# A change to a kernel

A Trainium2 kernel in raw Bass. Each change is traced through the code before it is run; then its result is given, and at the end why.

## The inputs

The reference program's inputs, by name, type and shape:

~~~text
L0_attn_x: float32 [1, 4096, 256]
L0_attn_w_in: float32 [512, 256]
L0_attn_b_in: float32 [512]
L0_attn_A: float32 [256, 64]
L0_attn_Bm: float32 [256, 64]
L0_attn_Cm: float32 [256, 64]
L0_attn_Dv: float32 [256]
L0_attn_w_out: float32 [256, 256]
L0_attn_b_out: float32 [256]
L0_attn_g_norm: float32 [256]
L0_ffn_wg: float32 [256, 8]
L0_ffn_w1: float32 [8, 256, 1024]
L0_ffn_b1: float32 [8, 1024]
L0_ffn_w2: float32 [8, 1024, 256]
L0_ffn_b2: float32 [8, 256]
L1_attn_Wq_down: float32 [256, 1024]
L1_attn_Wk_down: float32 [256, 1024]
L1_attn_Wv_down: float32 [256, 1024]
L1_attn_Wq_up_c: float32 [64, 8]
L1_attn_Wq_up_e: float32 [64, 8]
L1_attn_Wk_up_c: float32 [64, 8]
L1_attn_Wk_up_e: float32 [64, 8]
L1_attn_Wv_up: float32 [64, 16]
L1_attn_Wc: float32 [256, 256]
L1_ffn_input_ids: int32 [2, 128]
L1_ffn_gate_w: float32 [16, 256]
L1_ffn_gate_b: float32 [16]
L1_ffn_w13: float32 [16, 256, 256]
L1_ffn_w2: float32 [16, 256, 128]
L1_ffn_w13_s: float32 [256, 256]
L1_ffn_w2_s: float32 [256, 128]
~~~

## The kernel

This version passes the check below. Parts that the changes do not touch are left out, as marked.

~~~python
from contextlib import ExitStack
import concourse.bass as bass
from concourse import mybir
P = 128
ACT = mybir.ActivationFunctionType
ALU = mybir.AluOpType
AX = mybir.AxisListType
F32 = mybir.dt.float32
BF16 = mybir.dt.bfloat16
U32 = mybir.dt.uint32
F32R = mybir.dt.float32r
T = 4096
D = 256
DH = D // P
TS = 2
TP = T // TS
NS = 64
# ... lines 18 to 29 stand in the diff
CAP = K_MOE * ((T + E_MOE - 1) // E_MOE)
SLOTS = E_MOE * CAP
RMS_EPS = 1e-6
LN_EPS = 1e-5
HIGH, LOW = 0, 1
SPLIT = ((HIGH, HIGH), (LOW, HIGH), (HIGH, LOW))
class Parts:
    pass
class Steps:
    def __init__(self, sem, base=0):
        self.sem, self.base, self.n = sem, base, 0
    def link(self, eng, ins):
        self.n += 1
        ins.then_inc(self.sem, 1)
        eng.wait_ge(self.sem, self.base + self.n)
def project_in(nc, k, a):
    with ExitStack() as ctx:
        sb, sem = k.sbuf(ctx), k.stage_sem
        xT = sb("xsT", [P, DH, TP])
        sq = sb("xsq", [P, 2, DH, CH])
        rms = sb("rms", [P, 2, CH])
        sig = sb("gate_sig", [P, 2, CH])
# ... lines 52 to 69 stand in the diff
                sp.dma_start(xT[:, :, c * CH:(c + 1) * CH],
                             a["xs_T"].rearrange("(h p) t -> p h t", p=P)[:, :, c * CH:(c + 1) * CH]).then_inc(x_in[c], 16)
                if c == 0:
                    sp.dma_start(g[:, :], a["g_norm"].rearrange("(h p) -> p h", p=P),
                                 allow_slow_non_contiguous=True).then_inc(gb_in, 16)
# ... lines 75 to 109 stand in the diff
                dve.wait_ge(x_in[c], 16)
                if c >= 2:
                    dve.wait_ge(meansq, c - 1)
                dve.tensor_tensor(sq[:, c % 2, :, :], xT[:, :, cols], xT[:, :, cols], ALU.mult).then_inc(squares, 1)
            for c in range(NC):
                cols = slice(c * CH, (c + 1) * CH)
                dve.wait_ge(root, c + 1)
                dve.reciprocal(rms[:, c % 2, :], rms[:, c % 2, :]).then_inc(inv_ready, 1)
                dve.wait_ge(inv_ready, c + 1)
# ... lines 119 to 135 stand in the diff
            pe.wait_ge(const_ready, 5)
            for c in range(NC):
                pe.wait_ge(squares, c + 1)
                for h in range(DH):
# ... lines 140 to 334 stand in the diff
        block = loc.enter_context(nc.Block())
        @block.sync
        def _(sp):
            sp.dma_start(k.xpT[:, :, WARM:WARM + TP], a["x_proj"].rearrange("(h p) t -> p h t", p=P)).then_inc(back, 16)
            sp.wait_ge(back, 16)
def scan_steps(nc, k, a):
    U = 8
    with ExitStack() as ctx:
        sb, sem = k.sbuf(ctx), k.stage_sem
        h = sb("seq_h", [P, 2, DH, NS])
        ha = sb("seq_ha", [P, 2, DH, NS])
        u = sb("seq_u", [P, 2, DH, NS])
        junk = sb("seq_junk", [P, NS])
        xs = sb("seq_x", [P, DH, U])
        ys = sb("seq_y", [P, DH, U])
        zeroed, x_slab, ha_ready, u_ready, h_ready, y_ready, y_saved = (sem("seq_" + n) for n in (
            "zeroed", "x_slab", "ha_ready", "u_ready", "h_ready", "y_ready", "y_saved"))
        block = ctx.enter_context(nc.Block())
# ... lines 353 to 385 left out
        def _(act):
            with act.Fori(0, TP // U) as i:
                for t in range(U):
                    act.wait_ge(u_ready, i * U + t + 1)
                    act.activation(h[:, t % 2, :, :], u[:, t % 2, :, :], ACT.Tanh).then_inc(h_ready, 1)
# ... lines 391 to 395 left out
LNG = 4
class Norm:
# ... lines 398 to 402 left out
        added, aggregated, _, _, _ = k.ln_sems
# ... lines 404 to 409 left out
    def root(self, act, g):
        k = self.k
        _, aggregated, root, _, _ = k.ln_sems
        act.wait_ge(aggregated, NT // LNG * self.turn + g + 1)
        act.activation(k.rstd[:, g * LNG:(g + 1) * LNG], k.moments[:, g * LNG:(g + 1) * LNG, 1], ACT.Sqrt,
                       bias=k.eps[:, 1:2]).then_inc(root, 1)
    def apply(self, dve, g):
        k = self.k
        _, _, root, inv, normed = k.ln_sems
        dve.wait_ge(root, NT // LNG * self.turn + g + 1)
        dve.reciprocal(k.rstd[:, g * LNG:(g + 1) * LNG], k.rstd[:, g * LNG:(g + 1) * LNG]).then_inc(inv, 1)
        dve.wait_ge(inv, NT // LNG * self.turn + g + 1)
        for n in range(g * LNG, (g + 1) * LNG):
            last = dve.tensor_scalar(k.stream[:, n, :], k.stream[:, n, :], k.moments[:, n, 0:1], k.rstd[:, n:n + 1],
                                     ALU.subtract, ALU.mult)
        last.then_inc(normed, 1)
    def wait(self, eng, g):
        eng.wait_ge(self.k.ln_sems[4], NT // LNG * self.turn + g + 1)
NG_LN = NT // LNG
def project_out(nc, k, a, fold):
    norm = Norm(k)
    assert CH == LNG * P
    with ExitStack() as ctx:
        sb, sem = k.sbuf(ctx), k.stage_sem
        w = sb("w_out_sb", [P, DH, D])
        bo = sb("b_out_sb", [P, D])
        wg = sb("wg_sb", [P, DH, E_MOE])
# ... lines 437 to 466 stand in the diff
        def _(dve):
            NC = TP // CH
            for c in range(NC):
                cols = slice(c * CH, (c + 1) * CH)
                for h in range(DH):
                    dve.tensor_tensor(k.gateT[:, h, cols], k.xpT[:, h, WARM + c * CH:WARM + (c + 1) * CH],
                                      k.gateT[:, h, cols], ALU.mult).then_inc(z_ready, 1)
            for i in range(NPAIR):
                if i * 2 % LNG == 0:
                    dve.wait_ge(biased, i * 2 // LNG + 1)
                dve.wait_ge(projected, i + 1)
                pair = k.stream[:, 2 * i:2 * i + 2, :]
                dve.tensor_tensor(pair, pair, ps[:, i % 4, 0:D].unsqueeze(1).to_broadcast([P, 2, D]), ALU.add).then_inc(added, 1)
# ... lines 480 to 550 left out
        block = loc.enter_context(nc.Block())
        @block.gpsimd
        def _(pool):
            pool.iota(iota_i[:, :], pattern=[[1, 16]], base=0, channel_multiplier=0).then_inc(made, 1)
            pool.memset(k.before[:, :], 1.0).then_inc(tri, 1)
            pool.wait_ge(tri, 1)
            pool.affine_select(out=k.before[:, :], in_=k.before[:, :], compare_op=ALU.is_ge, fill=0.0,
                               base=-1, pattern=[[1, P]], channel_multiplier=-1).then_inc(tri, 1)
        @block.vector
        def _(dve):
            dve.wait_ge(made, 1)
            dve.tensor_copy(k.iota[:, :], iota_i[:, :]).then_inc(made, 1)
def route_tokens(nc, k, a, fold):
    with ExitStack() as ctx:
        sb, sem = k.sbuf(ctx), k.stage_sem
# ... lines 566 to 574 left out
        slot = sb("route_slot", [P, K_MOE, NT])
# ... lines 576 to 579 left out
        ps = k.psum
        block = ctx.enter_context(nc.Block())
        @block.sync
        def _(sp):
            fold["store"](sp)
        @block.gpsimd
        def _(pool):
            fold["lows"](pool)
        @block.tensor
        def _(pe):
            fold["tensor"](pe)
            pe.wait_ge(step, 4)
            pe.matmul(ps[:, 6, 0:2 * P], k.before[:, :], pairs[:, :, :, :], start=True, stop=True)
            pe.matmul(ps[:, 5, 0:2 * P], k.ones[:, :], pairs[:, :, :, :], start=True, stop=True).then_inc(prefixed, 1)
        @block.scalar
        def _(act):
            fold["scalar"](act)
            act.wait_ge(gap, 1)
            act.activation(k.gate[:, 1, :], k.gate[:, 0, :], ACT.Exp).then_inc(es, 1)
# ... lines 599 to 653 left out
def experts(nc, k, a):
    ST = CAP // P
    HT = HID // P
    G = CH // P
# ... lines 658 to 661 left out
        sb, sem = k.sbuf(ctx), k.stage_sem
# ... lines 663 to 671 left out
        b1 = sb("b1_sb", [P, E_MOE, HT])
        b2 = sb("b2_sb", [P, E_MOE, D])
        b1e = sb("b1_now", [P, HT])
        b_in, b1_ready, x_in, w1_in, w2_in, w1_high, w1_low, w2_high, w2_low = (sem("moe_" + n) for n in (
            "biases", "b1_ready", "x_in", "w1_in", "w2_in", "w1_high", "w1_low", "w2_high", "w2_low"))
        turned, x_high, x_low, hidden, relued, hid_high, hid_low, summed, saved, y_out, y_free = (sem("moe_" + n) for n in (
            "turned", "x_high", "x_low", "hidden", "relued", "hid_high", "hid_low", "summed", "saved", "y_out", "y_free"))
        ps = k.psum
        block = ctx.enter_context(nc.Block())
# ... lines 681 to 690 left out
            def load_x(e):
                sp.dma_start(xe[:, :, :], a["inbox"][bass.ds(e * CAP, CAP), :].rearrange("(s p) d -> p s d", p=P)).then_inc(x_in, 16)
# ... lines 693 to 830 left out
LAT = 64
NCH = T // CH
QT = CH // P
# ... lines 834 to 838 left out
    sb, sem = k.sbuf(ctx), k.sem
# ... lines 840 to 845 left out
    zeroed, down_in, up_in, folded, copied, turned, high, low = (sem("fold_" + n) for n in (
        "zeroed", "down_in", "up_in", "folded", "copied", "turned", "high", "low"))
    def load(sp):
        for w, src in enumerate((a["wq_down_T"], a["wk_down_T"], a["wv_down_T"])):
# ... lines 850 to 899 left out
def combine_and_project(nc, k, a):
    R = 12
    XR = 3
    NU = NCH * 2
    TURN, QKV = 2, 5
    PLAIN, ROT = 0, 1
    norm = Norm(k)
    with ExitStack() as ctx:
        sb, sem = k.sbuf(ctx), k.stage_sem
        xT = sb("x2_T", [P, 2, DH, XR * CH], F32R)
# ... lines 910 to 914 left out
        parts = sb("qk_split", [P, 2, 2, 2, CH], F32R)
        fetched = [sem(f"fetched{r}") for r in range(R)]
        first, added, turned, x_high, x_low = (sem("combine_" + n) for n in ("first", "added", "turned", "high", "low"))
# ... lines 918 to 920 left out
        projected, high, low = ([sem(f"qkv_{n}{r}") for r in (PLAIN, ROT)] for n in ("projected", "high", "low"))
        v_ones = sem("qkv_v_ones")
        stored = [[sem(f"qkv_stored{r}{b}") for b in (0, 1)] for r in (PLAIN, ROT)]
        ps = k.psum
        def columns(part, i):
            at = i % (2 * XR) * 2 * P
            return xT[:, part, :, at:at + 2 * P].rearrange("c h (p j) -> c h j p", j=2)
        def turn_bank(h):
            return ps[:, 7, h * 2 * P:(h + 1) * 2 * P].rearrange("c (j p) -> c j p", j=2)
        def bank(m, r, rot=0):
# ... lines 931 to 935 left out
        block = ctx.enter_context(nc.Block())
# ... lines 937 to 988 left out
            def project(out, weights, column, w, cols):
                for n, (wp, xp) in enumerate(SPLIT):
                    for h in range(DH):
                        last = pe.matmul(out, weights[:, wp, w, h, column:column + P], xT[:, xp, h, cols],
                                         start=(n == 0 and h == 0), stop=(n == 2 and h == DH - 1))
                return last
# ... lines 995 to 1077 left out
            def add(n, c):
                if c == 0:
                    dve.wait_ge(fetched[n % R], 32 * (n // R + 1))
                else:
                    dve.wait_ge(first, n + 1)
                dve.scalar_tensor_tensor(k.stream[:, n, :], got[:, n % R, c, :], k.gate[:, c, n:n + 1], k.stream[:, n, :],
                                         ALU.mult, ALU.add).then_inc(added if c else first, 1)
# ... lines 1085 to 1129 left out
MIDDLE = ((0, 7), (1, 6), (2, 5), (3, 4))
RISING = ((0, 1), (2, 3), (4, 5), (6, 7))
NPH = NH // 2
NSEG = NPH * len(MIDDLE)
SEGMENTS = RISING + (NPH - 2) * MIDDLE + RISING[::-1]
# ... lines 1135 to 1138 left out
S_BANKS = WIDE_S * RING_S
RING_ST = 7 - S_BANKS
# ... lines 1141 to 1145 left out
    rows = [(n, x, i, m) for n in range(NSEG) for x, qc in enumerate(SEGMENTS[n])
            for i in range(QT * qc, QT * qc + QT) for m in range(qc + 1)]
# ... lines 1148 to 1157 left out
    units, rows = attention_units()
# ... lines 1159 to 1163 left out
    pe, half, act, dve = 0, [0, 0], 0, 0
# ... lines 1165 to 1171 left out
        half[j] = begin + 30 + 0.42 * columns + (110 if diag else 0)
# ... lines 1173 to 1232 left out
        start, _, kind, x = min((c for c in can if c[0] <= soonest + SOON), key=lambda c: c[1])
# ... lines 1234 to 1268 left out
    units, rows = attention_units()
    plan_pe, plan_act, plan_dve, _ = attention_plan()
# ... lines 1271 to 1288 left out
        sb, sem = k.sbuf(ctx), k.stage_sem
# ... lines 1290 to 1303 left out
        consts, cleared, ones_in = (sem("at_" + n) for n in ("consts", "cleared", "ones_in"))
# ... lines 1305 to 1311 left out
        ps = k.psum
        block = ctx.enter_context(nc.Block())
# ... lines 1314 to 1551 left out
        sb, sem = k.sbuf(ctx), k.stage_sem
        wc = sb("wc_sb", [P, DH, D])
        loaded, projected, added = (sem("pa_" + n) for n in ("loaded", "projected", "added"))
        x_turned, high, low = (sem("x3_" + n) for n in ("turned", "high", "low"))
        ps = k.psum
        block = ctx.enter_context(nc.Block())
        @block.sync
        def _(sp):
            sp.dma_start(wc[:, :, :], a["wc"].rearrange("(h p) e -> p h e", p=P)).then_inc(loaded, 16)
# ... lines 1561 to 1585 left out
        def _(act):
            def turn(g):
                for i in range(g * PAIRS_LN, (g + 1) * PAIRS_LN):
                    act.wait_ge(x_turned, i + 1)
                    act.activation(xT[:, HIGH, :, i * 2 * P:(i + 1) * 2 * P],
                                   ps[:, 2 + i % 2, :].rearrange("c (h t) -> c h t", h=DH), ACT.Copy).then_inc(high, 1)
            for n in range(NT):
                if n % LNG == 2 and n // LNG >= 1:
                    norm.root(act, n // LNG - 1)
                if n % LNG == 3 and n // LNG >= 2:
                    turn(n // LNG - 2)
            norm.root(act, NG_LN - 1)
            turn(NG_LN - 2)
            turn(NG_LN - 1)
# ... lines 1600 to 1628 left out
        sb, sem = k.sbuf(ctx), k.stage_sem
# ... lines 1630 to 1642 left out
        loaded, logits, scored, step = (sem("we_" + n) for n in ("loaded", "logits", "scored", "step"))
        ps = k.psum
        block = ctx.enter_context(nc.Block())
        @block.sync
        def _(sp):
            sp.dma_start(wg[:, :, :], a["gate_w_T"].rearrange("(h p) e -> p h e", p=P)).then_inc(loaded, 16)
            sp.dma_start(gb[:, :], a["gate_b"].partition_broadcast(P)).then_inc(loaded, 16)
# ... lines 1650 to 1665 left out
        def _(act):
            act.wait_ge(loaded, 32)
            act.activation(wg_part[:, HIGH, :, :], wg[:, :, :], ACT.Copy).then_inc(w_split, 1)
            for c in range(NCH):
                act.wait_ge(l_chunk, c + 1)
                act.activation(logits_T[:, c * CH:(c + 1) * CH], ps[0:NE, c % 4, :], ACT.Copy).then_inc(l_copied, 1)
            act.wait_ge(logits, 1)
            act.activation(scores[:, :, :], ps[:, 4, :].rearrange("p (n e) -> p n e", e=NE), ACT.Sigmoid).then_inc(scored, 1)
# ... lines 1674 to 1700 left out
def swiglu_experts(nc, k, a, xT, out):
# ... lines 1702 to 1704 left out
    with ExitStack() as ctx:
        sb, sem = k.sbuf(ctx), k.stage_sem
        w_raw = k.attnT[:, 0, 0:WCOLS + D]
        w_part = sb("w_part", [P, 2, 2, WCOLS + D], F32R)
        sig = sb("sig", [P, 2, CH])
# ... lines 1710 to 1712 left out
        w_in, w_high, w_low, stored = (sem("sw_" + n) for n in ("w_in", "w_high", "w_low", "stored"))
        up_done, sig_done, t_done, full, high, low, down_done, added = (sem("sw_" + n) for n in (
            "up", "sig", "t", "full", "high", "low", "down", "added"))
        ps = k.psum
        block = ctx.enter_context(nc.Block())
# ... lines 1718 to 1772 left out
        def _(act):
# ... lines 1774 to 1777 left out
            def sigmoid(e, b, c):
# ... lines 1779 to 1787 left out
            def first():
# ... lines 1789 to 1803 left out
        def _(pool):
            def weights(e, b):
                pool.wait_ge(w_high, e + 1)
                pool.tensor_tensor(w_part[:, b, LOW, :], w_raw[:, :], w_part[:, b, HIGH, :].bitcast(F32), ALU.subtract).then_inc(w_low, 1)
            pool.sem_inc(w_low, 1)
            weights(0, 0)
            with pool.Fori(0, NE // 2) as i:
                weights(2 * i + 1, 1)
                weights(2 * i + 2, 0)
        @block.vector
        def _(dve):
# ... lines 1815 to 1828 left out
            def first():
# ... lines 1830 to 1850 left out
def build_program(nc, a, out):
    with ExitStack() as ctx:
        k = Parts()
        k.passing = []
        def stage_sem(name):
            k.passing.append(nc.alloc_semaphore(name=name))
            return k.passing[-1]
        k.stage_sem = stage_sem
        k.sem = lambda name: nc.alloc_semaphore(name=name)
        k.sbuf = lambda c: (lambda name, shape, dt=F32: c.enter_context(nc.sbuf_tensor(name, shape, dt)))
        sb = k.sbuf(ctx)
        k.psum = ctx.enter_context(nc.psum_tensor("psum", [P, 8, CH], F32))
        k.stream = sb("stream", [P, NT, D])
        k.ident = sb("ident", [P, P])
        k.ones = sb("ones", [P, P])
        k.zeros = sb("zeros", [P, D])
        k.eps = sb("eps", [P, 2])
        k.stats = sb("stats", [P, NT, 6])
        k.moments = sb("moments", [P, NT, 2])
        k.rstd = sb("rstd", [P, NT])
# ... lines 1871 to 1877 stand in the diff
        k.gate = sb("gate", [P, K_MOE, NT])
# ... lines 1879 to 1886 left out
def build_attention(nc, k, a, out):
    with ExitStack() as ctx:
        sb = k.sbuf(ctx)
# ... lines 1890 to 1894 left out
        with ExitStack() as inner:
            si = k.sbuf(inner)
# ... lines 1897 to 1901 left out
        xT = sb("x3_T", [P, 2, DH, T], F32R)
        project_attention(nc, k, a, xT)
        free_semaphores(nc, k)
        k.comb = sb("comb", [P, NEX, NT])
        weigh_experts(nc, k, a, xT)
        swiglu_experts(nc, k, a, xT, out)
def build_scan(nc, k, a):
    with ExitStack() as scan:
        ss = k.sbuf(scan)
        k.xpT, k.gateT = ss("xpT", [P, DH, XW]), ss("gateT", [P, DH, TP])
# ... lines 1912 to 1919 stand in the diff
            reload_x(nc, k, a)
# ... lines 1921 to 1924 left out
        with ExitStack() as routing:
            a["fold_parts"] = nc.dram_tensor("fold_parts", [P, 2 * 3 * DH * D], F32).ap()
            a["rot_parts"] = nc.dram_tensor("rot_parts", [P, 2 * 2 * DH * P], F32).ap()
# ... lines 1928 to 1966 left out
    for name, (shape, dt) in SCRATCH.items():
# ... lines 1968 to 1972 left out
~~~

## The check

Each version is built for the chip and then run in the instruction-level simulator with its race detector on. The run must end, and the outputs must be finite and agree with the reference within bounds. A version can fail by a data race, a semaphore race, a deadlock, NaN or inf, wrong values, a read of memory that it has not written, or a refusal by the build. The simulator fills memory that was never written with NaN and refuses most reads of bytes that still belong to an earlier tile.

## Change 1, to the kernel above

~~~diff
--- before.py
+++ after.py
@@ -18,12 +18,16 @@
 NT = T // P
 NPAIR = TP // P
 CH = 512
-CHUNKS = 8
+CHUNKS = 16
 LEN = TP // CHUNKS
 WARM = 20
-BL = 12
-RING_X = 4
-XW = WARM + TP + LEN - BL + 2 * BL
+XW = WARM + TP + LEN
+BX = 4
+BY = 16
+JR, RR = 16, 8
+X_RUNS = ((0, 8), (8, 32), (32, (WARM + LEN) // BX))
+RUN_ORDER = (0, 2, 1)
+HELD = 32
 E_MOE = 8
 K_MOE = 2
 HID = 1024
@@ -52,18 +56,33 @@
         w = sb("w_in_sb", [P, DH, 2 * D])
         g = sb("g_norm_sb", [P, DH])
         b = sb("b_in_sb", [P, 2 * DH])
-        w_in, gb_in = sem("w_in_in"), sem("gb_in")
+        cm = sb("cm_sb", [P, DH, NS])
+        bexp = sb("b_spread_out", [P, 2, 2, DH, DH, NS], F32R)
+        w_in, gb_in, bm_in, ab_in = sem("w_in_in"), sem("gb_in"), sem("bm_in"), sem("ab_in")
         x_in = [sem(f"xsT_in{c}") for c in range(TP // CH)]
         const_ready, squares, meansq, root, scaled = (sem(n) for n in (
             "ones_ready", "squares_ready", "meansq_ready", "root_ready", "scaled_ready"))
         inv_ready, projected, drained, sigmoid, gated = (sem(n) for n in (
             "inv_rms_ready", "xz_ready", "xz_drained", "gate_sigmoid", "gate_done"))
-        cm = sb("cm_sb", [P, DH, NS])
-        ab_in, csum, copied, a_copied = (sem(n) for n in ("ab_in", "csum_ready", "csum_copied", "a_copied"))
-        diag = k.stream[:, :, :].rearrange("p n c -> p (n c)").rearrange("p (s q) -> p s q", s=NS)
+        cleared, b_zero, b_high, b_low, b_saved = (sem(n) for n in (
+            "x_rows_cleared", "b_rows_zero", "b_high", "b_low", "b_rows_saved"))
+        summed, copied, y_zero, x_high, x_low = (sem(n) for n in (
+            "csum_ready", "csum_copied", "y_weights_zero", "x_high", "x_low"))
         NC = TP // CH
+        NX = DH * NC
         ps = k.psum
         block = ctx.enter_context(nc.Block())
+        held = k.stream[:, :, :].rearrange("p n c -> p (n c)").rearrange("p (b q h e) -> p b q h e", q=2, h=DH, e=BX * CHUNKS)
+        late = sq[:, :, :, :].rearrange("p i h c -> p (i h c)").rearrange("p (b q h e) -> p b q h e", q=2, h=DH, e=BX * CHUNKS)
+        def x_parts(i):
+            b0, b1 = X_RUNS[i]
+            return held[:, b0:b1] if b1 <= HELD else late[:, 0:b1 - b0]
+        def x_part(i, part, h):
+            return x_parts(i)[:, :, part, h, :].rearrange("p b (t c) -> p b t c", c=CHUNKS)
+        def x_steps(i, h):
+            b0, b1 = X_RUNS[i]
+            over = k.xpT[:, h, b0 * BX:b0 * BX + TP].rearrange("p (c l) -> p c l", l=LEN)[:, :, 0:(b1 - b0) * BX]
+            return over.rearrange("p c (b t) -> p b t c", t=BX)
         @block.sync
         def _(sp):
             for c in range(NC):
@@ -75,35 +94,47 @@
                     sp.dma_start(b[:, :], a["b_in"].rearrange("(e p) -> p e", p=P),
                                  allow_slow_non_contiguous=True).then_inc(gb_in, 16)
                     sp.dma_start(w[:, :, :], a["w_in_T"].rearrange("(h p) e -> p h e", p=P)).then_inc(w_in, 16)
-            for dst, src in ((k.A, a["A"]), (k.B, a["Bm"]), (cm, a["Cm"])):
+                    sp.dma_start(k.B[:, :, :], a["Bm"].rearrange("(h p) s -> p h s", p=P)).then_inc(bm_in, 16)
+            for dst, src in ((k.A, a["A"]), (cm, a["Cm"])):
                 sp.dma_start(dst[:, :, :], src.rearrange("(h p) s -> p h s", p=P)).then_inc(ab_in, 16)
             sp.dma_start(k.Dv[:, :], a["Dv"].rearrange("(h p) -> p h", p=P), allow_slow_non_contiguous=True).then_inc(ab_in, 16)
-            sp.wait_ge(k.zeros_ready, 1)
-            for e in range(8):
-                sp.dma_start(a["inbox"][e * 1024:(e + 1) * 1024, :].rearrange("(s p) c -> p s c", p=P),
-                             k.zeros[:, :].unsqueeze(1).to_broadcast([P, 8, D])).then_inc(k.inbox_zeroed, 16)
-            sp.wait_ge(drained, DH * NC)
+            sp.wait_ge(b_low, DH)
+            sp.dma_start(a["b_rows"], bexp[:, :, :, :, :, :].rearrange("p u q h g s -> p (u q h g s)").bitcast(F32)).then_inc(b_saved, 16)
+            sp.wait_ge(b_saved, 16)
+            for j in range(JR):
+                sp.dma_start(k.Bw[RR * j:RR * j + RR, :, :].bitcast(F32),
+                             a["b_rows"].rearrange("(m j) (r e) -> j r m e", j=JR, r=RR)[j]).then_inc(k.b_in, 16)
+            sp.wait_ge(x_low, DH)
+            for u in range(2):
+                save_x(sp, k, a, 0, u, x_parts(0))
+            sp.wait_ge(cleared, 2)
+            sp.wait_ge(k.rows_saved[0], 32)
+            for blk in range(2):
+                load_x_rows(sp, k, a, blk)
+            for n, i in enumerate(RUN_ORDER[1:]):
+                sp.wait_ge(x_low, DH * (n + 2))
+                for u in range(2):
+                    save_x(sp, k, a, i, u, x_parts(i))
             sp.dma_start(a["x_proj"].rearrange("(h p) t -> p h t", p=P), k.xpT[:, :, WARM:WARM + TP]).then_inc(k.x_saved, 16)
-            sp.wait_ge(ab_in, 64)
+            sp.wait_ge(ab_in, 48)
+            sp.wait_ge(k.rows_saved[len(X_RUNS) - 1], 32)
         @block.gpsimd
         def _(pool):
             pool.memset(k.ident[:, :], 0.0).then_inc(const_ready, 1)
             pool.memset(k.ones[:, :], 1.0).then_inc(const_ready, 1)
             pool.memset(k.eps[:, 0:1], RMS_EPS).then_inc(const_ready, 1)
             pool.memset(k.eps[:, 1:2], LN_EPS).then_inc(const_ready, 1)
-            pool.memset(k.zeros[:, :], 0.0).then_inc(k.zeros_ready, 1)
             pool.wait_ge(const_ready, 4)
             pool.affine_select(out=k.ident[:, :], in_=k.ident[:, :], compare_op=ALU.not_equal, fill=1.0,
                                base=0, pattern=[[-1, P]], channel_multiplier=1).then_inc(const_ready, 1)
-            pool.wait_ge(const_ready, 5)
-            pool.wait_ge(copied, 1)
-            for s in range(0, NS, 16):
-                pool.tensor_tensor(diag[:, s:s + 16, :], k.ident[:, :].unsqueeze(1).to_broadcast([P, 16, P]),
-                                   k.csum[:, 0, s:s + 16].unsqueeze(2).to_broadcast([P, 16, P]), ALU.mult).then_inc(k.diags, 1)
+            pool.memset(bexp[:, :, :, :, :, :].bitcast(F32), 0.0).then_inc(b_zero, 1)
+            for i in range(2):
+                pool.memset(k.X[:, i, :, :, :].bitcast(F32), 0.0).then_inc(cleared, 1)
+            pool.memset(k.Wy[:, :, :], 0.0).then_inc(y_zero, 1)
+            pool.memset(k.zeros[:, :], 0.0).then_inc(k.zeros_ready, 1)
         @block.vector
         def _(dve):
-            dve.memset(k.xpT[:, :, 0:WARM], 0.0)
-            dve.memset(k.xpT[:, :, WARM + TP:], 0.0)
+            dve.memset(k.xpT[:, :, 0:WARM], 0.0).then_inc(drained, 1)
             dve.wait_ge(gb_in, 32)
             for c in range(NC):
                 cols = slice(c * CH, (c + 1) * CH)
@@ -119,17 +150,31 @@
                 for h in range(DH):
                     dve.scalar_tensor_tensor(xT[:, h, cols], xT[:, h, cols], g[:, h:h + 1], rms[:, c % 2, :],
                                              ALU.mult, ALU.mult).then_inc(scaled, 1)
-                if c == NC - 1:
-                    dve.wait_ge(csum, 1)
-                    dve.tensor_copy(k.csum[:, 0, :], ps[:, 1, 0:NS]).then_inc(copied, 1)
-                    dve.tensor_copy(k.csum[:, 1, :], ps[:, 1, 0:NS]).then_inc(copied, 1)
-                    dve.tensor_copy(ps[:, 0, 0:DH * NS].rearrange("p (h s) -> p h s", h=DH), k.A[:, :, :]).then_inc(a_copied, 1)
+                if c == 1:
+                    dve.wait_ge(b_high, DH)
+                    for h in range(DH):
+                        dve.tensor_tensor(bexp[:, LOW, :, h, h, :], k.B[:, h, :].unsqueeze(1).to_broadcast([P, 2, NS]),
+                                          bexp[:, HIGH, :, h, h, :].bitcast(F32), ALU.subtract).then_inc(b_low, 1)
+            dve.wait_ge(meansq, NC)
+            for n, i in enumerate(RUN_ORDER):
+                for h in range(DH):
+                    dve.wait_ge(x_high, DH * n + h + 1)
+                    dve.tensor_tensor(x_part(i, LOW, h).bitcast(F32R), x_steps(i, h), x_part(i, HIGH, h), ALU.subtract).then_inc(x_low, 1)
+            dve.wait_ge(summed, 1)
+            dve.tensor_copy(k.A2[:, :], ps[:, 0, 0:P]).then_inc(copied, 1)
+            dve.tensor_copy(k.csum[:, 0, :], ps[:, 2, 0:NS]).then_inc(copied, 1)
+            dve.tensor_copy(k.csum[:, 1, :], ps[:, 2, 0:NS]).then_inc(copied, 1)
+            dve.wait_ge(y_zero, 1)
+            for h in range(DH):
+                rows = slice(h * NS, (h + 1) * NS)
+                spots = k.Wy[rows, :, :].rearrange("p t m -> p (t m)")[:, h:h + (BY - 1) * (2 * BY + DH) + 1:2 * BY + DH]
+                dve.tensor_copy(spots, ps[rows, 1, 0:1].to_broadcast([NS, BY])).then_inc(copied, 1)
             for c in range(NC):
                 cols = slice(c * CH, (c + 1) * CH)
                 for h in range(DH):
                     n = c * DH + h
                     dve.wait_ge(sigmoid, n + 1)
-                    dve.scalar_tensor_tensor(k.gateT[:, h, cols], ps[:, 4 + n % 2, :], b[:, DH + h:DH + h + 1],
+                    dve.scalar_tensor_tensor(k.gateT[:, h, cols], ps[:, 4 + n % 4, :], b[:, DH + h:DH + h + 1],
                                              sig[:, n % 2, :], ALU.add, ALU.mult).then_inc(gated, 1)
         @block.tensor
         def _(pe):
@@ -140,195 +185,224 @@
                     last = pe.matmul(ps[:, c, :], k.ones[:, :], sq[:, c % 2, h, :], start=(h == 0), stop=(h == DH - 1))
                 last.then_inc(meansq, 1)
             pe.wait_ge(w_in, 16)
+            def project(e, c, bank):
+                for h in range(DH):
+                    last = pe.matmul(ps[:, bank, :], w[:, h, e * P:(e + 1) * P], xT[:, h, c * CH:(c + 1) * CH],
+                                     start=(h == 0), stop=(h == DH - 1))
+                last.then_inc(projected, 1)
             for c in range(NC):
-                if c == 1:
-                    pe.wait_ge(ab_in, 64)
-                    pe.wait_ge(root, NC)
-                    for h in range(DH):
-                        last = pe.matmul(ps[:, 1, 0:NS], k.ones[:, :], cm[:, h, :], start=(h == 0), stop=(h == DH - 1))
-                    last.then_inc(csum, 1)
-                cols = slice(c * CH, (c + 1) * CH)
                 pe.wait_ge(scaled, DH * (c + 1))
-                for e in range(2 * DH):
-                    bank = 6 + e if e < DH else 4 + (e - DH)
-                    if c >= 1:
-                        if e < DH:
-                            pe.wait_ge(drained, DH * (c - 1) + e + 1)
-                        else:
-                            pe.wait_ge(gated, DH * (c - 1) + e - DH + 1)
-                    for h in range(DH):
-                        last = pe.matmul(ps[:, bank, :], w[:, h, e * P:(e + 1) * P], xT[:, h, cols],
-                                         start=(h == 0), stop=(h == DH - 1))
-                    last.then_inc(projected, 1)
+                for e in range(DH):
+                    n = c * DH + e
+                    if n >= 4:
+                        pe.wait_ge(drained, 1 + n - 3)
+                    project(e, c, 4 + n % 4)
+            pe.wait_ge(ab_in, 48)
+            pe.wait_ge(root, NC)
+            pe.transpose(ps[:, 0, 0:P], k.A[:, :, :].rearrange("p h s -> p (h s)"), k.ident[:, :])
+            for h in range(DH):
+                pe.matmul(ps[:, 2, 0:NS], k.ones[:, :], cm[:, h, :], start=(h == 0), stop=(h == DH - 1))
+            for rows in (slice(0, NS), slice(NS, P)):
+                for h in range(DH):
+                    last = pe.matmul(ps[rows, 1, 0:1], cm[:, h, :], k.ones[:, 0:1], start=(h == 0), stop=(h == DH - 1))
+            last.then_inc(summed, 1)
+            for c in range(NC):
+                for e in range(DH):
+                    n = c * DH + e
+                    if n < 4:
+                        pe.wait_ge(drained, 1 + NX - 4 + n + 1)
+                    else:
+                        pe.wait_ge(gated, n - 3)
+                    project(DH + e, c, 4 + n % 4)
         @block.scalar
         def _(act):
             act.wait_ge(const_ready, 5)
             for c in range(NC):
                 act.wait_ge(meansq, c + 1)
+                if c == 2:
+                    act.wait_ge(bm_in, 16)
+                    act.wait_ge(b_zero, 1)
+                    for h in range(DH):
+                        act.activation(bexp[:, HIGH, :, h, h, :], k.B[:, h, :].unsqueeze(1).to_broadcast([P, 2, NS]), ACT.Copy).then_inc(b_high, 1)
                 if c >= 2:
                     act.wait_ge(scaled, DH * (c - 1))
                 act.activation(rms[:, c % 2, :], ps[:, c, :], ACT.Sqrt, bias=k.eps[:, 0:1], scale=1.0 / D).then_inc(root, 1)
-            for c in range(NC):
-                cols = slice(c * CH, (c + 1) * CH)
-                for e in range(2 * DH):
-                    act.wait_ge(projected, 2 * DH * c + e + 1)
-                    if e < DH:
-                        act.activation(k.xpT[:, e, WARM + c * CH:WARM + (c + 1) * CH], ps[:, 6 + e, :], ACT.Identity, bias=b[:, e:e + 1]).then_inc(drained, 1)
-                    else:
-                        n = c * DH + e - DH
-                        if n >= 2:
-                            act.wait_ge(gated, n - 1)
-                        act.activation(sig[:, n % 2, :], ps[:, 4 + n % 2, :], ACT.Sigmoid, bias=b[:, e:e + 1]).then_inc(sigmoid, 1)
+            for n in range(NX):
+                c, e = n // DH, n % DH
+                act.wait_ge(projected, n + 1)
+                act.activation(k.xpT[:, e, WARM + c * CH:WARM + (c + 1) * CH], ps[:, 4 + n % 4, :], ACT.Identity, bias=b[:, e:e + 1]).then_inc(drained, 1)
+            act.wait_ge(drained, 1 + NX)
+            act.wait_ge(meansq, NC)
+            for i in RUN_ORDER:
+                for h in range(DH):
+                    act.activation(x_part(i, HIGH, h).bitcast(F32R), x_steps(i, h), ACT.Copy).then_inc(x_high, 1)
+            for n in range(NX):
+                e = n % DH
+                act.wait_ge(projected, NX + n + 1)
+                if n >= 2:
+                    act.wait_ge(gated, n - 1)
+                act.activation(sig[:, n % 2, :], ps[:, 4 + n % 4, :], ACT.Sigmoid, bias=b[:, DH + e:DH + e + 1]).then_inc(sigmoid, 1)
+def save_x(eng, k, a, i, u, parts):
+    b0, b1 = X_RUNS[i]
+    rows = 2 * DH * BX * CHUNKS
+    eng.dma_start(a["x_rows"][b0:b1, :, u * rows:(u + 1) * rows].rearrange("b p e -> p b e"),
+                  parts.rearrange("p b q h e -> p b (q h e)")).then_inc(k.rows_saved[i], 16)
+def load_x_rows(sp, k, a, blk):
+    for j in range(JR):
+        sp.dma_start(k.X[RR * j:RR * j + RR, blk % 2, :, j, :].bitcast(F32),
+                     a["x_rows"][blk].rearrange("(m j) (r e) -> j r m e", j=JR, r=RR)[j]).then_inc(k.rows_in[blk % 2], 16)
 def scan_chunks(nc, k, a):
-    GW = CHUNKS * NS
-    NB = (WARM + LEN) // BL
-    B0 = WARM // BL
-    T0 = WARM % BL
-    NLOOP = 5
-    CUT = 48
-    GROUPS = ((slice(0, 1), slice(0, CUT)), (slice(1, 2), slice(0, CUT)), (slice(0, 2), slice(CUT, NS)))
-    NG = len(GROUPS)
+    STEPS = WARM + LEN
+    NBX = STEPS // BX
+    NBY = LEN // BY
+    G = 4
+    GD = P // G
+    GW = GD * CHUNKS
+    POOL_D = 88
+    RING = 3
     with ExitStack() as ctx:
         sb, sem = k.sbuf(ctx), k.stage_sem
-        hist = sb("h_hist", [P, 2, BL, DH, GW])
-        diag = k.stream[:, :, :].rearrange("p n c -> p (n c)").rearrange("p (s q) -> p s q", s=NS)
-        xb = sb("x_times_b", [P, RING_X, DH, GW])
-        xs = sb("x_slab", [P, 2, DH, CHUNKS, BL])
-        warm = sb("warm_end", [P, DH, GW])
-        diff = sb("seam_diff", [P, DH, NS, CHUNKS - 1])
+        hist = sb("h_ring", [P, RING, P, CHUNKS])
+        ha = sb("h_times_a", [P, P, CHUNKS])
+        warm = sb("warm_end", [P, P, CHUNKS])
+        yT = sb("y_turned", [P, CHUNKS, 2 * BY])
         count = sb("seam_count", [P, 1])
-        xs_ready, xb_ready, ha_ready, u_ready, h_ready, y_done, y_taken, h_zero, warm_kept = (
-            sem("ch_" + n) for n in ("xs", "xb", "ha", "u", "h", "y_done", "y_taken", "h_zero", "warm"))
+        xb_ready, pool_ha, dve_ha, u_ready, h_ready, y_step, y_turned, y_taken, warm_kept = (
+            sem("ch_" + n) for n in ("xb", "pool_ha", "dve_ha", "u", "h", "y_step", "y_turned", "y_taken", "warm"))
         compared, counted, summed, told = (sem("ch_" + n) for n in ("compared", "counted", "summed", "told"))
+        k.x_in = [sem(f"po_x_in{g}") for g in range(NG_LN)]
         ps = k.psum
-        ha, A = ps[:, 3:5, :], ps[:, 0, 0:DH * NS].rearrange("p (h s) -> p h s", h=DH)
+        pool_parts = [(32 * g, min(32 * g + 32, POOL_D)) for g in range(G) if 32 * g < POOL_D]
+        NPP = len(pool_parts)
         block = ctx.enter_context(nc.Block())
-        def part(tile, i):
-            halves, states = GROUPS[i]
-            return tile.rearrange("p h (s c) -> p h s c", s=NS)[:, halves, states, :]
-        def over_chunks(tile, i):
-            halves, states = GROUPS[i]
-            shape = [P, halves.stop - halves.start, states.stop - states.start, CHUNKS]
-            return tile[:, halves, states].unsqueeze(3).to_broadcast(shape)
-        def u(i):
-            if i < DH:
-                return ps[:, 5 + i, 0:CUT * CHUNKS].rearrange("p (h s c) -> p h s c", h=1, c=CHUNKS)
-            return ps[:, 7, 0:DH * (NS - CUT) * CHUNKS].rearrange("p (h s c) -> p h s c", h=DH, c=CHUNKS)
+        def u(g):
+            return ps[:, 4 + g, :].rearrange("p (d c) -> p d c", c=CHUNKS)
+        def state(t, d0, d1):
+            return hist[:, t % RING, d0:d1, :]
+        @block.sync
+        def _(sp):
+            loaded = 0
+            for blk in range(2, NBX):
+                for i, (b0, b1) in enumerate(X_RUNS):
+                    if b0 == blk and i:
+                        sp.wait_ge(k.rows_saved[i], 32)
+                sp.wait_ge(xb_ready, G * BX * (blk - 1))
+                load_x_rows(sp, k, a, blk)
+                if blk >= 12 and loaded < NG_LN:
+                    for i in range(1, len(X_RUNS)):
+                        if loaded == 0:
+                            sp.wait_ge(k.rows_saved[i], 32)
+                    rows = slice(loaded * LNG // 2, (loaded + 1) * LNG // 2)
+                    sp.dma_start(k.stream[:, :, :].rearrange("p (i j) c -> p i (j c)", j=2)[:, rows, :],
+                                 a["x"].rearrange("(i p j) c -> p i (j c)", p=P, j=2)[:, rows, :]).then_inc(k.x_in[loaded], 16)
+                    if loaded == 0:
+                        sp.wait_ge(k.zeros_ready, 1)
+                    sp.dma_start(a["inbox"][loaded * 1024:(loaded + 1) * 1024, :].rearrange("(s p) c -> p s c", p=P),
+                                 k.zeros[:, :].unsqueeze(1).to_broadcast([P, 8, D])).then_inc(k.inbox_zeroed, 16)
+                    loaded += 1
+        @block.tensor
+        def _(pe):
+            def products(t):
+                blk, tl = t // BX, t % BX
+                if tl == 0:
+                    pe.wait_ge(k.rows_in[blk % 2], 16 * JR * (blk // 2 + 1))
+                for g in range(G):
+                    if t:
+                        pe.wait_ge(h_ready, G * (t - 1) + g + 1)
+                    for m in (2 * g, 2 * g + 1):
+                        half = (m % 2) * JR * CHUNKS
+                        last = pe.matmul(ps[:, 4 + g, half:half + JR * CHUNKS], k.Bw[:, m, :],
+                                         k.X[:, blk % 2, m, :, tl * CHUNKS:(tl + 1) * CHUNKS], start=True, stop=True)
+                    last.then_inc(xb_ready, 1)
+            def outputs(t):
+                n = t - WARM
+                by, tl = n // BY, n % BY
+                if tl == 0 and by >= 2:
+                    pe.wait_ge(y_turned, by - 1)
+                pe.wait_ge(h_ready, G * (t + 1))
+                for g in range(G):
+                    last = pe.matmul(ps[GD * g:GD * (g + 1), 1 + by % 2, :], k.Wy[:, tl, :],
+                                     state(t, GD * g, GD * (g + 1)).rearrange("p d c -> p (d c)"), start=(tl == 0), stop=(tl == BY - 1))
+                last.then_inc(y_step, 1)
+            pe.wait_ge(k.b_in, 16 * JR)
+            for t in range(STEPS + 1):
+                if t < STEPS:
+                    products(t)
+                if t - 1 >= WARM:
+                    outputs(t - 1)
+            pe.wait_ge(counted, 1)
+            pe.matmul(ps[:, 4, 0:1], k.ones[:, :], count[:, :], start=True, stop=True).then_inc(summed, 1)
+        @block.gpsimd
+        def _(pool):
+            for t in range(1, STEPS):
+                for g, (d0, d1) in enumerate(pool_parts):
+                    pool.wait_ge(h_ready, G * (t - 1) + g + 1)
+                    pool.tensor_tensor(ha[:, d0:d1, :], state(t - 1, d0, d1),
+                                       k.A2[:, d0:d1].unsqueeze(2).to_broadcast([P, d1 - d0, CHUNKS]), ALU.mult).then_inc(pool_ha, 1)
         @block.vector
         def _(dve):
-            dve.memset(hist[:, 1, BL - 1, :, :], 0.0).then_inc(h_zero, 1)
-            def columns(B):
-                return k.xpT[:, :, bass.ds(B * BL, TP)].rearrange("p h (c l) -> p h c l", l=LEN)[:, :, :, 0:BL]
-            def steps(B, slot):
-                for t in range(BL):
-                    prev = hist[:, slot, t - 1] if t else hist[:, 1 - slot, BL - 1]
-                    for i in range(NG):
-                        n = NG * BL * B + NG * t + i
-                        if isinstance(n, int) and n < NG:
-                            dve.wait_ge(h_zero, 1)
-                        else:
-                            dve.wait_ge(h_ready, n - NG + 1)
-                        dve.tensor_tensor(part(ha, i), part(prev, i), over_chunks(A, i), ALU.mult).then_inc(ha_ready, 1)
-                    for i in range(NG):
-                        n = NG * BL * B + NG * t + i
-                        dve.wait_ge(xb_ready, n + 1)
-                        dve.wait_ge(ha_ready, n + 1)
-                        dve.tensor_tensor(u(i), part(ha, i), part(xb[:, t % RING_X], i), ALU.add).then_inc(u_ready, 1)
-            def take_y(B, bank, first=0):
-                dve.wait_ge(y_done, B - B0 + 1)
-                cols = columns(B)
-                for h in range(DH):
-                    y = ps[:, 1 + bank, 0:BL * DH * CHUNKS].rearrange("p (t h c) -> p h c t", t=BL, h=DH)[:, h, :, first:]
-                    last = dve.scalar_tensor_tensor(cols[:, h, :, first:], cols[:, h, :, first:], k.Dv[:, h:h + 1], y, ALU.mult, ALU.add)
-                last.then_inc(y_taken, 1)
-            for B in range(NLOOP):
-                steps(B, B % 2)
-                if B > B0:
-                    if B == B0 + 1:
+            def decay(t):
+                dve.wait_ge(h_ready, G * t)
+                dve.tensor_tensor(ha[:, POOL_D:P, :], state(t - 1, POOL_D, P),
+                                  ps[:, 0, POOL_D:P].unsqueeze(2).to_broadcast([P, P - POOL_D, CHUNKS]), ALU.mult).then_inc(dve_ha, 1)
+            def add(t, g):
+                dve.wait_ge(xb_ready, G * t + g + 1)
+                if g < NPP:
+                    dve.wait_ge(pool_ha, NPP * (t - 1) + g + 1)
+                if GD * (g + 1) > POOL_D:
+                    dve.wait_ge(dve_ha, t)
+                dve.tensor_tensor(u(g), u(g), ha[:, GD * g:GD * (g + 1), :], ALU.add).then_inc(u_ready, 1)
+            def turn_y(by):
+                dve.wait_ge(y_step, BY * (by + 1))
+                if by:
+                    dve.wait_ge(y_taken, by)
+                dve.transpose(yT[:, :, :], ps[:, 1 + by % 2, :].rearrange("p (d c) -> p c d", c=CHUNKS)).then_inc(y_turned, 1)
+            def take_y(by, h):
+                dve.wait_ge(y_turned, by + 1)
+                cols = k.xpT[:, h, WARM:WARM + TP].rearrange("p (c l) -> p c l", l=LEN)[:, :, by * BY:(by + 1) * BY]
+                y = yT[:, :, :].rearrange("p c (t h) -> p c t h", h=DH)[:, :, :, h]
+                last = dve.scalar_tensor_tensor(cols, cols, k.Dv[:, h:h + 1], y, ALU.mult, ALU.add)
+                if h == DH - 1:
+                    last.then_inc(y_taken, 1)
+            for t in range(1, STEPS):
+                by, tl = (t - WARM) // BY - 1, (t - WARM) % BY
+                add(t, 0)
+                add(t, 1)
+                decay(t)
+                add(t, 2)
+                add(t, 3)
+                if by >= 0 and tl == 2:
+                    turn_y(by)
+                elif by >= 0 and tl in (4, 6):
+                    if by == 0:
                         dve.wait_ge(k.x_saved, 16)
-                    take_y(B - 1, (B - 1) % 2, T0 if B == B0 + 1 else 0)
-            with dve.Fori(0, (NB - NLOOP) // 2) as i:
-                for j in range(2):
-                    steps(2 * i + NLOOP + j, (NLOOP + j) % 2)
-                    take_y(2 * i + NLOOP + j - 1, (NLOOP + j - 1) % 2)
-            dve.wait_ge(h_ready, NG * (WARM + LEN))
-            dve.wait_ge(warm_kept, NG)
-            for g in range(DH):
-                last = dve.tensor_tensor(diff[:, g, :, :], warm[:, g, :].rearrange("p (s c) -> p s c", s=NS)[:, :, 1:],
-                                         hist[:, (NB - 1) % 2, BL - 1, g, :].rearrange("p (s c) -> p s c", s=NS)[:, :, 0:CHUNKS - 1], ALU.not_equal)
-            last.then_inc(compared, 1)
+                    take_y(by, (tl - 4) // 2)
+            dve.wait_ge(h_ready, G * STEPS)
+            dve.wait_ge(warm_kept, G)
+            diff = ha[:, :, :].rearrange("p d c -> p (d c)")[:, 0:P * (CHUNKS - 1)]
+            dve.tensor_tensor(diff.rearrange("p (d c) -> p d c", c=CHUNKS - 1), warm[:, :, 1:], state(STEPS - 1, 0, P)[:, :, 0:CHUNKS - 1],
+                              ALU.not_equal).then_inc(compared, 1)
+            turn_y(NBY - 1)
             dve.wait_ge(compared, 1)
-            dve.tensor_reduce(count[:, :], diff[:, :, :, :].rearrange("p h s c -> p (h s c)"), AX.X, ALU.add).then_inc(counted, 1)
-            take_y(NB - 1, (NB - 1) % 2)
+            dve.tensor_reduce(count[:, :], diff, AX.X, ALU.add).then_inc(counted, 1)
+            for h in range(DH):
+                take_y(NBY - 1, h)
             dve.wait_ge(summed, 1)
-            dve.tensor_copy(k.bad[:, :], ps[:, 7, 0:1]).then_inc(told, 1)
+            dve.tensor_copy(k.bad[:, :], ps[:, 4, 0:1]).then_inc(told, 1)
             dve.wait_ge(told, 1)
-        @block.gpsimd
-        def _(pool):
-            def products(B, slot):
-                pool.wait_ge(xs_ready, B + 1)
-                for t in range(BL):
-                    for i in range(NG):
-                        n = NG * BL * B + NG * t + i
-                        if not isinstance(n, int) or n >= NG * RING_X:
-                            pool.wait_ge(u_ready, n - NG * RING_X + 1)
-                        halves, states = GROUPS[i]
-                        out = part(xb[:, t % RING_X], i).rearrange("p h s c -> p h c s")
-                        shape = list(out.shape)
-                        x = xs[:, slot, halves, :, t].unsqueeze(3).to_broadcast(shape)
-                        b = k.B[:, halves, states].unsqueeze(2).to_broadcast(shape)
-                        pool.tensor_tensor(out, x, b, ALU.mult).then_inc(xb_ready, 1)
-            for B in range(3):
-                products(B, B % 2)
-            with pool.Fori(0, (NB - 3) // 2) as i:
-                for j in range(2):
-                    products(2 * i + 3 + j, (3 + j) % 2)
         @block.scalar
         def _(act):
-            def slab(B, slot):
-                src = k.xpT[:, :, bass.ds(B * BL, TP)].rearrange("p h (c l) -> p h c l", l=LEN)[:, :, :, 0:BL]
-                if not isinstance(B, int) or B >= 2:
-                    act.wait_ge(xb_ready, NG * BL * (B - 1))
-                act.activation(xs[:, slot, :, :, :], src, ACT.Copy).then_inc(xs_ready, 1)
-            def steps(B, slot):
-                for t in range(BL):
-                    if t == BL // 2 and not (isinstance(B, int) and B == NB - 1):
-                        slab(B + 1, 1 - slot)
-                    for i in range(NG):
-                        n = NG * BL * B + NG * t + i
-                        act.wait_ge(u_ready, n + 1)
-                        if isinstance(B, int) and B * BL + t == WARM - 1:
-                            act.activation(part(warm, i), u(i), ACT.Tanh).then_inc(warm_kept, 1)
-                        act.activation(part(hist[:, slot, t], i), u(i), ACT.Tanh).then_inc(h_ready, 1)
-            slab(0, 0)
-            for B in range(NLOOP):
-                if B >= B0 + 2:
-                    act.wait_ge(y_done, B - B0 - 1)
-                steps(B, B % 2)
-            with act.Fori(0, (NB - NLOOP) // 2) as i:
-                for j in range(2):
-                    act.wait_ge(y_done, 2 * i + NLOOP + j - B0 - 1)
-                    steps(2 * i + NLOOP + j, (NLOOP + j) % 2)
-        @block.tensor
-        def _(pe):
-            pe.wait_ge(k.diags, 4)
-            def outputs(B, j):
-                pe.wait_ge(h_ready, NG * BL * (B + 1))
-                for s in range(NS):
-                    last = pe.matmul(ps[:, 1 + j, 0:BL * DH * CHUNKS], diag[:, s, :],
-                                     hist[:, j, :, :, :].rearrange("p t h (s c) -> p (t h) s c", s=NS)[:, :, s, :],
-                                     start=(s == 0), stop=(s == NS - 1))
-                last.then_inc(y_done, 1)
-            for B in range(B0, NLOOP):
-                if B >= B0 + 2:
-                    pe.wait_ge(y_taken, B - B0 - 1)
-                outputs(B, B % 2)
-            with pe.Fori(0, (NB - NLOOP) // 2) as i:
-                for j in range(2):
-                    pe.wait_ge(y_taken, 2 * i + NLOOP + j - B0 - 1)
-                    outputs(2 * i + NLOOP + j, (NLOOP + j) % 2)
-            pe.wait_ge(counted, 1)
-            pe.matmul(ps[:, 7, 0:1], k.ones[:, :], count[:, :], start=True, stop=True).then_inc(summed, 1)
+            for t in range(STEPS):
+                if t - RING >= WARM:
+                    act.wait_ge(y_step, t - RING - WARM + 1)
+                for g in range(G):
+                    if t:
+                        act.wait_ge(u_ready, G * (t - 1) + g + 1)
+                    else:
+                        act.wait_ge(xb_ready, g + 1)
+                    if t == WARM - 1:
+                        act.activation(warm[:, GD * g:GD * (g + 1), :], u(g), ACT.Tanh).then_inc(warm_kept, 1)
+                    act.activation(state(t, GD * g, GD * (g + 1)), u(g), ACT.Tanh).then_inc(h_ready, 1)
 def reload_x(nc, k, a):
     with ExitStack() as loc:
         back = k.sem("x_back")
@@ -437,30 +511,21 @@
         xt = sb("route_xT", [P, 2, DH, CH])
         logits_T = sb("route_logits_T", [E_MOE, T])
         loaded, bo_in, biased, wg_in, z_ready, projected, added = (sem("po_" + n) for n in ("loaded", "bo_in", "biased", "wg_in", "z", "proj", "added"))
-        x_in = [sem(f"po_x_in{g}") for g in range(NG_LN)]
         turned, copied, l_done, l_copied, scored = (sem("route_" + n) for n in ("turned", "copied", "l_done", "l_copied", "scored"))
         ps = k.psum
         block = ctx.enter_context(nc.Block())
         @block.sync
         def _(sp):
-            def load_x(g):
-                rows = slice(g * LNG // 2, (g + 1) * LNG // 2)
-                sp.dma_start(k.stream[:, :, :].rearrange("p (i j) c -> p i (j c)", j=2)[:, rows, :],
-                             a["x"].rearrange("(i p j) c -> p i (j c)", p=P, j=2)[:, rows, :]).then_inc(x_in[g], 16)
             sp.dma_start(w[:, :, :], a["w_out_T"].rearrange("(h p) e -> p h e", p=P)).then_inc(loaded, 16)
             sp.dma_start(bo[:, :], a["b_out"].partition_broadcast(P)).then_inc(bo_in, 16)
-            load_x(0)
-            load_x(1)
             sp.dma_start(wg[:, :, :], a["wg"].rearrange("(h p) e -> p h e", p=P)).then_inc(wg_in, 16)
-            for g in range(2, NG_LN):
-                load_x(g)
             fold["load"](sp)
         @block.gpsimd
         def _(pool):
             fold["zeros"](pool)
             pool.wait_ge(bo_in, 16)
             for g in range(NG_LN):
-                pool.wait_ge(x_in[g], 16)
+                pool.wait_ge(k.x_in[g], 16)
                 tiles = k.stream[:, g * LNG:(g + 1) * LNG, :]
                 pool.tensor_tensor(tiles, tiles, bo[:, :].unsqueeze(1).to_broadcast([P, LNG, D]), ALU.add).then_inc(biased, 1)
         @block.vector
@@ -1871,7 +1936,6 @@
         k.ln_sems = [k.sem("ln_" + n) for n in ("stats", "aggregated", "root", "inv", "normed")]
         k.ln_turn = 0
         k.x_saved = k.sem("x_saved")
-        k.diags = k.sem("diags")
         k.zeros_ready, k.inbox_zeroed = k.sem("zeros_ready"), k.sem("inbox_zeroed")
         k.iota = sb("iota", [P, 16])
         k.before = sb("before", [P, P])
@@ -1912,8 +1976,19 @@
         k.Dv = ss("Dv_sb", [P, DH])
         k.bad = ss("bad", [P, 1], mybir.dt.int32)
         k.A, k.B, k.csum = (ss(n, [P, DH, NS]) for n in ("A_sb", "B_sb", "csum_sb"))
-        project_in(nc, k, a)
-        scan_chunks(nc, k, a)
+        k.rows_saved = [k.stage_sem(f"x_rows_saved{i}") for i in range(len(X_RUNS))]
+        k.rows_in = [k.stage_sem(f"x_rows_in{i}") for i in range(2)]
+        k.b_in = k.stage_sem("b_rows_in")
+        a["x_rows"] = nc.dram_tensor("x_rows", [(WARM + LEN) // BX, P, RR * BX * CHUNKS], F32).ap()
+        a["b_rows"] = nc.dram_tensor("b_rows", [P, RR * P], F32).ap()
+        with ExitStack() as inner:
+            si = k.sbuf(inner)
+            k.X = si("x_spread", [P, 2, P // JR, JR, BX * CHUNKS], F32R)
+            k.Bw = si("b_spread", [P, P // JR, P], F32R)
+            k.A2 = si("a_turned", [P, P])
+            k.Wy = si("y_weights", [P, BY, 2 * BY])
+            project_in(nc, k, a)
+            scan_chunks(nc, k, a)
         seams = nc.values_load(k.bad[0:1, 0:1], min_val=0, max_val=P * D * NS)
         with nc.If(seams > 0):
             nc.all_engine_barrier()
~~~

### Trace

1. Hunks in order.
 - Constants: `CHUNKS` 16, so `LEN` is 128. `XW = WARM + TP + LEN` is 2196. New are `BX`, `BY`, `JR`, `RR`, `X_RUNS`, `RUN_ORDER` and `HELD`.
 - `project_in` tiles: `bexp`, new semaphores, and views `held` (over `k.stream`) and `late` (over `sq`).
 - Sync: `b_rows` and `x_rows` through DRAM. Inbox zeroing and the `drained` wait leave.
 - Pool: clears `bexp`, `k.X`, `k.Wy`; the diagonal build leaves with `k.diags`.
 - Vector, tensor, scalar: splits of B and x, `A2`, `Wy`, two projection passes over banks 4 to 7.
 - `scan_chunks`: rewritten. States lie on partitions, ring of 3, banks 4 to 7 for u, 1 and 2 for y, 0 for A.
 - `project_out`: x loads move to `scan_chunks`, under `k.x_in`.
 - `build_scan`: new tiles, DRAM tensors, semaphores, and an inner stack.

2. Shapes of the views. `k.stream` has 32·256 = 8192 floats per partition. One b takes 2·2·64 = 256, so `held` has 32 blocks. `late` has 2048/256 = 8 blocks and five are used. `STEPS` is 148, `NBX` 37, and the runs are 0..8, 8..32, 32..37. For run 2, `x_steps` starts at column 128 and its last column is 128 + 15·128 + 19 = 2067. The written range ends at `WARM + TP` = 2068, so the tail without its memset is not read here. Each operand has three free dimensions.

3. Are the first 20 columns ordered? `dve.memset(k.xpT[:, :, 0:WARM], 0.0).then_inc(drained, 1)` gives 1, and eight ACT drains give 9. `act.wait_ge(drained, 1 + NX)` is 9, before the first x read. Vector reads after `x_high`, so it is covered too. Could an ACT drain stand in for the memset's count? The first drain needs `projected`, which needs `scaled`, incremented by Vector behind the memset. The Vector queue is strict FIFO, so the counts have one order.

4. Projection banks. First pass, n=4 waits `drained` 2: memset plus drain 0, bank 4 free. n=7 waits 5, drain 3. Second pass, n=0 waits 1+8-4+0+1 = 6, which is drain 4, the last user of bank 4; n=3 waits 9. n=4 waits `gated` 1. `projected` ends at 16, as `NX + n + 1` asks. Banks 0 to 2 are rewritten after `pe.wait_ge(root, NC)`, when ACT has read all four mean squares. `ab_in` receives three DMAs, 48.

5. B split. ACT waits `bm_in` 16 and `b_zero` 1 at c=2. Does Vector, waiting `b_high` 2 at c=1, block it? ACT at c=2 needs `meansq` 3, whose squares precede that Vector loop, and its `scaled` 2 wait follows the B copies and is met by c=0. No cycle. The DMA to `b_rows` waits `b_low` 2, which carries `b_high` and `b_zero`. Row index r is (u q h) and column e is (g s), 8·128 = 1024. `Bw[8j:8j+8]` takes [8, 8, 128] from the `[j]` slice, the same shape.

6. x split and saves. `late` overlays `sq`; ACT and Vector both pass `meansq` ≥ 4, so PE has finished reading `sq`. The sync waits on `x_low` are 2, 4, 6 for runs 0, 2, 1, matching `RUN_ORDER`. The `x_proj` DMA lost its `drained` wait, but `x_low` 6 follows `x_high`, which follows `drained` 9. The run-2 save reads `sq`, freed at stage end; `sp.wait_ge(k.rows_saved[len(X_RUNS) - 1], 32)` covers both DMAs. The run-1 save reads `k.stream`, which persists.

7. Loads into `k.X`. The first two blocks wait `cleared` 2 and `rows_saved[0]` 32. In the scan, block 2 waits `xb_ready` 16, all products of block 0. Block 36 waits 560, blocks 0 to 34. PE waits 256 for blocks 0 and 1 and 512 for block 2. Block 2's DMAs are issued only after block 0's full 256 was seen, so partial counts cannot satisfy the earlier wait. Block 8 waits `rows_saved[1]`, block 32 `rows_saved[2]`. The off-diagonal bytes of `k.X` are the memset's, so every matmul column reads written data.

8. `A2` and `Wy`. The transpose turns A [d, (h s)] into [(h s), d]. `Wy` spots lie at 34·tl + h, which is row tl, column 2·tl + h, with 16 of them below 512. The memset is ordered by `y_zero`. Outputs at partitions 64 and 32g are legal column tiles by the Trainium skill's TensorE page.

9. Scan recurrence, t=0: ACT waits `xb_ready` g+1 and takes tanh of the products; previous state is zero. At t=1, Pool waits `h_ready` g+1 and writes parts (0,32), (32,64), (64,88). Vector's `decay(1)` waits 4 and writes 88..128. `add(1, 2)` waits `pool_ha` 3 and `dve_ha` 1, both halves of 64..96. For `ha`, `add(1, 3)` needs only `dve_ha`. PE writes bank 4+g for t=1 after `h_ready` g+1, when ACT has left it. At t=147, `add(147, 0)` waits `xb_ready` 589, product count 4·147+1. Pool touches SBUF only; each Vector operation has one PSUM input and fp32 output. ACT at WARM-1 reads twice and increments `h_ready` after the second read.

10. Ring of 3. State 23 overwrites slot 2, which held 20. ACT waits `y_step` 1, from `outputs(20)`. Pool and Vector readers of 20 made `ha` for 21, covered by `u_ready` of 23. PE runs `outputs(20)` in iteration 21, before 23 is needed. Iteration 148 issues `outputs(147)`.

11. Output banks. Each block of 16 steps accumulates in bank 1+by%2 with `start=(tl == 0)` per quadrant; the Trainium skill's PSUM page makes groups in different quadrants independent. by=2 starts at t=52 and waits `y_turned` 1, incremented in Vector's t=38. by=7 starts at t=132 and waits 6, issued at t=118. Does the Vector transpose mix groups? It works in 32×32 blocks: each quadrant's (t h) rows by 32 d for one c become d rows, leaving partition 32g+d. `take_y` reads [P, 16, 16] for both operands. `x_saved` is awaited before xpT is overwritten. The last loop trip reaches by=6; by=7 is handled after it.

12. Seam test. Step 147 of chunk c-1 is column (c-1)·128+147 = c·128+19, the warm end of chunk c. `diff` reuses `ha` after all adds; 128·15 = 1920 floats fit. Bank 4 is written after `counted`, and `bad` is copied after `summed`.

13. Stream and inbox. Blocks 12 to 19 load eight groups after `rows_saved[1]`, waited at block 8. `zeros_ready` 1 precedes the first inbox DMA. Eight DMAs give 128, as before. `k.x_in` is made with `stage_sem` and awaited in `project_out`. Would a semaphore release between the stages break it? Lines 1921 to 1924 are left out, so this stays open; no printed line frees there.

14. Space in the scan: stream 32, xpT 17.2, gateT 16, X 64, Bw 4, Wy 2, A2 0.5, ring 24, ha 8, warm 8, yT 2 KiB, about 178 KiB, plus a few KiB of small tiles. `project_in` adds about 45 KiB to the same 136, about 181. The limit is 208.

15. Weighing. No printed ordering, bank or index fails. The riskiest new access is the reuse of `k.X` by the row loads, closed by `sp.wait_ge(xb_ready, G * BX * (blk - 1))`. What remains is the lifetime of `k.x_in` across unprinted lines and the three-dimensional PSUM transpose. The forecast is a pass.

Verdict before the run: it passes the check (chance of passing: 77 in 100).

### Result

The version passed the check. It also gave the right result on a Trainium2 chip.

## Why change 1 passed

A near version produced NaN or inf:

~~~text
NonfiniteError: x_rows has 4096 nan elements, 100%
~~~

From that version to this one (the hunks that bear on the fault; 7 others are left out):

~~~diff
--- before.py
+++ after.py
@@ -26,6 +26,6 @@
 BY = 16
 JR, RR = 16, 8
-SEGMENTS = ((0, 8), (8, 32), (32, (WARM + LEN) // BX))
-SEG_ORDER = (0, 2, 1)
+X_RUNS = ((0, 8), (8, 32), (32, (WARM + LEN) // BX))
+RUN_ORDER = (0, 2, 1)
 HELD = 32
 E_MOE = 8
@@ -76,10 +76,10 @@
         late = sq[:, :, :, :].rearrange("p i h c -> p (i h c)").rearrange("p (b q h e) -> p b q h e", q=2, h=DH, e=BX * CHUNKS)
         def x_parts(i):
-            b0, b1 = SEGMENTS[i]
+            b0, b1 = X_RUNS[i]
             return held[:, b0:b1] if b1 <= HELD else late[:, 0:b1 - b0]
         def x_part(i, part, h):
             return x_parts(i)[:, :, part, h, :].rearrange("p b (t c) -> p b t c", c=CHUNKS)
         def x_steps(i, h):
-            b0, b1 = SEGMENTS[i]
+            b0, b1 = X_RUNS[i]
             over = k.xpT[:, h, b0 * BX:b0 * BX + TP].rearrange("p (c l) -> p c l", l=LEN)[:, :, 0:(b1 - b0) * BX]
             return over.rearrange("p c (b t) -> p b t c", t=BX)
@@ -244,5 +244,5 @@
                 act.activation(sig[:, n % 2, :], ps[:, 4 + n % 4, :], ACT.Sigmoid, bias=b[:, DH + e:DH + e + 1]).then_inc(sigmoid, 1)
 def save_x(eng, k, a, i, u, parts):
-    b0, b1 = SEGMENTS[i]
+    b0, b1 = X_RUNS[i]
     rows = 2 * DH * BX * CHUNKS
     eng.dma_start(a["x_rows"][b0:b1, :, u * rows:(u + 1) * rows].rearrange("b p e -> p b e"),
~~~

The easiest place to break is the name of the run table. Each function looks up a global when it is called, and `build_program` runs after the whole module has been executed. The kernel already binds, further down, `SEGMENTS = RISING + (NPH - 2) * MIDDLE + RISING[::-1]`, and `RISING` begins (0, 1), (2, 3), (4, 5).

The near version's own `SEGMENTS` was therefore replaced before use. In `save_x` its `b0, b1 = SEGMENTS[i]` gave (0, 1) for i = 0, so only block 0 of `x_rows` was saved. `sp.wait_ge(k.rows_saved[0], 32)` was still met, because it counts two DMAs and not blocks. `load_x_rows` then took blocks 0 and 1, and block 1 had never been written.

One such load covers 8·8·64 = 4096 elements, which matches "4096 nan elements, 100%". That it was block 1's first load is likely; the message names only `x_rows`.

`X_RUNS` is rebound in no printed line. Run 0 stays (0, 8), and `held[:, b0:b1]` and the save both cover blocks 0 to 7 before either load. The deciding rule, late lookup of a module global, comes from the code and Python; the message confirms the unwritten read.

The trace in hindsight. Steps 6 and 7 decided the forecast: saves in `RUN_ORDER`, then loads behind `rows_saved`. They rest on step 2's "the runs are 0..8, 8..32, 32..37", which is true, but no step asked whether a later module line rebinds the new constants, the one thing that broke the near version.

Step 14 is false: "`project_in` adds about 45 KiB", giving "about 181". The tiles are 16 + 8 + 4 + 4 + 4 + 0.5 + 4 = 40.5 KiB, so about 176 with the same 136, plus a few KiB of small tiles. The limit is still far off.

Step 13 left the lifetime of `k.x_in` open over left-out lines; the pass settles that for the simulator, and the correct chip run agrees. The same holds for the PSUM transpose doubted in step 15.

To carry over. When a change adds a module-level constant to a file with many stages, search the rest of the module for a later binding of the same name, since the functions use the last one. Then check that the blocks saved under a semaphore include every block loaded behind it.
